# A change to a kernel

A Trainium2 kernel in raw Bass. Each change is traced through the code before it is run; then its result is given, and at the end why.

## The inputs

The reference program's inputs, by name, type and shape:

~~~text
x: float32 [8, 256, 256]
ctx_1024: float32 [8, 256, 256]
L0_xattn_Wq: float32 [256, 256]
L0_xattn_bq: float32 [256]
L0_xattn_Wk: float32 [256, 256]
L0_xattn_bk: float32 [256]
L0_xattn_Wv: float32 [256, 256]
L0_xattn_bv: float32 [256]
L0_xattn_Wo: float32 [256, 256]
L0_xattn_bo: float32 [256]
L0_ffn_router_w1: float32 [256, 128]
L0_ffn_router_w2: float32 [128, 16]
L0_ffn_w1: float32 [16, 256, 512]
L0_ffn_w2: float32 [16, 256, 512]
L0_ffn_w3: float32 [16, 512, 256]
L1_xattn_Wq: float32 [1024, 256]
L1_xattn_bq: float32 [1024]
L1_xattn_Wk: float32 [1024, 256]
L1_xattn_bk: float32 [1024]
L1_xattn_Wv: float32 [1024, 256]
L1_xattn_bv: float32 [1024]
L1_xattn_Wo: float32 [256, 1024]
L1_ffn_router_w: float32 [8, 256]
L1_ffn_w1: float32 [256, 3072]
L1_ffn_w2: float32 [3072, 256]
L2_ffn_ln_gamma: float32 [256]
L2_ffn_ln_beta: float32 [256]
L2_ffn_fc1_q: int32 [256, 1024]
L2_ffn_fc1_scales: float32 [2, 1024]
L2_ffn_fc1_bias: float32 [1024]
L2_ffn_fc2_q: int32 [1024, 256]
L2_ffn_fc2_scales: float32 [8, 256]
L2_ffn_fc2_bias: float32 [256]
L3_xattn_in_proj_weight: float32 [768, 256]
L3_xattn_in_proj_bias: float32 [768]
L3_xattn_out_proj_weight: float32 [256, 256]
L3_xattn_out_proj_bias: float32 [256]
L3_ffn_weight: float32 [256, 256]
L3_ffn_bias: float32 [256]
~~~

## The kernel

This version passes the check below. Parts that the changes do not touch are left out, as marked.

~~~python
from contextlib import ExitStack
import concourse.bass as bass
from concourse import mybir
P = 128
F32 = mybir.dt.float32
F32R = mybir.dt.float32r
I32 = mybir.dt.int32
U32 = mybir.dt.uint32
ALU = mybir.AluOpType
ACT = mybir.ActivationFunctionType
AX = mybir.AxisListType
B, S, D = 8, 256, 256
TILES = B * S // P
KC = D // P
TB = S // P
EPS = 1e-5
BANK = 512
def first(n):
    return isinstance(n, int) and n == 0
def after(engine, sem, n):
    if not (isinstance(n, int) and n <= 0):
        engine.wait_ge(sem, n)
# ... lines 23 to 26 left out
        last = nc.vector.bn_stats(buf.stats[:, j, :], src[:, tile0 + j, :])
# ... lines 28 to 31 left out
        last = nc.vector.bn_aggr(buf.mv[:, j, :], buf.stats[:, j, :])
# ... lines 33 to 35 left out
def norm_rstd(nc, pool, chip, sem, buf, n, count):
    pool.wait_ge(sem["veps"], count + 1)
    nc.gpsimd.tensor_tensor(buf.rstd[:, 0:n], buf.veps[:, 0:n], chip.minus_half[:, 0:n], ALU.pow).then_inc(sem["rstd"], 1)
def norm_apply(nc, dve, src, sem, buf, tile0, n, count, out, sem_out):
    dve.wait_ge(sem["rstd"], count + 1)
    for j in range(n):
        last = nc.vector.tensor_scalar(out[:, j, :], src[:, tile0 + j, :], buf.mv[:, j, 0:1], buf.rstd[:, j:j + 1],
                                       ALU.subtract, ALU.mult)
# ... lines 44 to 58 left out
def norm_buffers(nc, ctx, stage, n):
    buf = Bufs()
    buf.stats = ctx.enter_context(nc.sbuf_tensor(f"{stage}_stats", [P, n, 6], F32))
    buf.mv = ctx.enter_context(nc.sbuf_tensor(f"{stage}_mv", [P, n, 2], F32))
    buf.veps = ctx.enter_context(nc.sbuf_tensor(f"{stage}_veps", [P, n], F32))
    buf.rstd = ctx.enter_context(nc.sbuf_tensor(f"{stage}_rstd", [P, n], F32))
    return buf
def head_attention(nc, chip, stage, w, prefetch):
    H, HD = 16, 64
    SCALE = HD ** -0.5
    E = H * HD
    NCH = E // P
    HPC = P // HD
    NU = NCH * TB
    NB = 2
    NPROB = 4
    NPB = 3
    LAG = 3
    VSTEP = P + HD
    CPR = BANK // S
    NKQ = NCH // CPR
    NV = TB * E // BANK
    STEP = {"hT": 6, ("k", 0): 7, ("q", 0): 8, ("k", 1): 9, ("q", 1): 10, ("k", 2): 11, ("v", 0): 12, ("q", 2): 13, ("v", 1): 14,
            ("k", 3): 15, ("q", 3): NU, ("v", 2): NU + LAG, ("v", 3): NU + LAG + 1}
# ... lines 83 to 94 left out
    def rounds_at(s, b, more, delay=0):
        if first(b):
            own = [name for name in rounds if name in FIRST_STEP and FIRST_STEP[name] + delay == s]
        else:
            own = [name for name in rounds if STEP[name] + delay == NU + s]
        return [(name, b) for name in own] + [(name, b + 1) for name in rounds if more and STEP[name] + delay == s]
    with ExitStack() as ctx:
        def sb(name, shape, dt=F32):
            return ctx.enter_context(nc.sbuf_tensor(f"{stage}_{name}", shape, dt))
        def pb(name, shape):
            return ctx.enter_context(nc.psum_tensor(f"{stage}_{name}", shape, F32))
        nb = norm_buffers(nc, ctx, stage, TB)
        hn = sb("hn", [P, TB, D])
        hT_hi, hT_lo = sb("hT_hi", [P, KC, S], F32R), sb("hT_lo", [P, KC, S], F32R)
        ctxT = sb("ctxT", [P, KC, S])
        ctx_hi, ctx_lo = sb("ctx_hi", [P, KC, S], F32R), sb("ctx_lo", [P, KC, S], F32R)
        k_hi = sb("k_hi", [P, H, S], F32R)
        k_lo = sb("k_lo", [P, H, S], F32R)
        q2 = sb("q2", [P, H, S], F32R)
        vb = sb("vb", [P, TB, (NCH - 1) * HPC * P + HPC * VSTEP])
        prob = sb("prob", [P, NPROB, 2, S])
        probT = sb("probT", [P, 2, KC, 2, S])
        oT = sb("oT", [P, NCH, TB, P])
        nmax = sb("nmax", [P, NPROB, 2])
        rsum = sb("rsum", [P, NPROB, 2])
        rinv = sb("rinv", [P, NPROB, 2])
        ps_score = [pb(f"score{i}", [P, 2, S]) for i in range(NB)]
        ps_T = [pb(f"T{i}", [P, KC, 2, P]) for i in range(2)]
        ps_o = pb("o", [P, S])
# ... lines 124 to 130 stand in the diff
        def projected(f, name):
            r = rounds.index(name)
            return proj[r % NPB], f * PER[r % NPB] + r // NPB + 1
        def consumed(f, name):
            if name == "hT":
                return sem["hT_lo"], f + 1
            what, i = name
            if what == "v":
                return sem["vb"], f * NV + i + 1
            return sem[what + "_lo"], f * NCH + (i + 1) * CPR
        block = ctx.enter_context(nc.Block())
        @block.sync
        def _(sp):
            def context(f):
                if not first(f):
                    sp.wait_ge(sem["ctx_lo"], f)
                for kc in range(KC):
                    sp.dma_start(ctxT[:, kc, :], chip.ctxT_dram[kc * P:(kc + 1) * P, bass.ds(f * S, S)]).then_inc(sem["ctx"], 16)
            tiles = chip.x_rows.rearrange("(t p) d -> p t d", p=P)
            context(0)
            sp.dma_start(chip.x[:, 0:TB, :], tiles[:, 0:TB, :]).then_inc(sem["x"], 16)
            sp.dma_start(chip.x[:, TB:TILES, :], tiles[:, TB:TILES, :]).then_inc(sem["x_rest"], 16)
            context(1)
            n = prefetch.beside(sp, sem["wload"])
            with sp.Fori(2, B) as f:
                context(f)
            sp.wait_ge(sem["vb"], B * NV)
            n += prefetch.behind(sp, sem["wload"])
            sp.wait_ge(sem["wload"], 16 * n)
        @block.tensor
        def _(pe):
            def claim(f, name):
# ... lines 163 to 165 left out
                elif not first(f):
                    last_of_bank = rounds[r::NPB][-1]
                    pe.wait_ge(*consumed(f - 1, last_of_bank))
                    if r == OUT:
                        after(pe, sem["xadd"], f - 1)
                return ps_p[r % NPB]
            def front(f, name):
                if name == "hT":
                    pe.wait_ge(sem["hn"], f + 1)
                else:
                    if first(f) and name[1] == 0:
# ... lines 177 to 188 left out
                elif name[0] == "v":
# ... lines 190 to 193 left out
                                                start=(n == 0), stop=(n == len(passes) - 1))
                else:
                    hi, lo = (ctx_hi, ctx_lo) if name[0] == "k" else (hT_hi, hT_lo)
                    passes = [(wt, x, kc) for wt, x in ((W_hi, hi), (W_hi, lo), (W_lo, hi)) for kc in range(KC)]
                    for o in range(CPR):
                        c = name[1] * CPR + o
                        for n, (wt, x, kc) in enumerate(passes):
                            last = nc.tensor.matmul(ps[:, o * S:(o + 1) * S], wt[:, kc, c * P:(c + 1) * P], x[:, kc, :],
                                                    start=(n == 0), stop=(n == len(passes) - 1))
                last.then_inc(projected(f, name)[0], 1)
            def scores(b, u):
                c, hh, qt = unit(u)
                if qt == 0:
                    pe.wait_ge(sem["k_lo"], b * NCH + c + 1)
                    pe.wait_ge(sem["k_copy"], b * H + hh[1] + 1)
                    pe.wait_ge(sem["q_lo"], b * NCH + c + 1)
                after(pe, sem["prob"], b * NU + u + 1 - NB)
                for i in range(2):
                    q = q2[:, hh[i], qt * P:(qt + 1) * P]
                    nc.tensor.matmul(ps_score[u % NB][:, i, :], q, k_hi[:, hh[i], :], start=True, stop=False)
# ... lines 214 to 222 stand in the diff
            def weighted_values(b, c):
                if c % (NCH // 2) == 0:
                    pe.wait_ge(sem["vb"], b * NV + (1 if c == 0 else 2) * TB)
                pe.wait_ge(sem["probT"], b * NU + TB * (c + 1))
                after(pe, sem["oT"], b * NCH + c)
                for kc in range(KC):
                    for i in range(2):
                        at = (2 * c + i) * P + i * HD
                        last = nc.tensor.matmul(ps_o[i * HD:(i + 1) * HD, :], vb[:, kc, at:at + HD], probT[:, c % 2, kc, i, :],
                                                start=(kc == 0), stop=(kc == KC - 1))
                last.then_inc(sem["pv"], 1)
            def output(b):
                pe.wait_ge(sem["oT"], (b + 1) * NCH)
                held = rounds[OUT::NPB][-1]
                pe.wait_ge(*consumed(b + 1 if not isinstance(b, int) or b < B - 1 else b, held))
                after(pe, sem["xadd"], b)
                for qt in range(TB):
                    for c in range(NCH):
                        last = nc.tensor.matmul(ps_p[OUT][:, qt * D:(qt + 1) * D], oT[:, c, qt, :], w.WoT[:, c, :],
                                                start=(c == 0), stop=(c == NCH - 1))
                last.then_inc(sem["out"], 1)
            def batch(b, more):
                for s in range(NU):
                    scores(b, s)
                    if s >= LAG:
                        transposes(b, s - LAG)
                    elif not first(b):
                        transposes(b - 1, NU + s - LAG)
                    if s == OUT_STEP and not first(b):
                        output(b - 1)
                    if s > LAG and (s - LAG) % TB == 0:
                        weighted_values(b, (s - LAG) // TB - 1)
                    elif s <= LAG and (NU + s - LAG) % TB == 0 and not first(b):
                        weighted_values(b - 1, (NU + s - LAG) // TB - 1)
                    for name, f in rounds_at(s, b, more):
                        front(f, name)
# ... lines 259 to 261 left out
            batch(0, True)
            with pe.Fori(1, B - 1) as b:
                batch(b, True)
            batch(B - 1, False)
            for u in range(NU - LAG, NU + 1):
                if u < NU:
# ... lines 268 to 272 left out
        def _(dve):
            def weights_low(what):
                W, W_hi, W_lo = weights[what]
                dve.wait_ge(sem["w_hi"], SPLIT.index(what) + 1)
                if what == "q":
                    nc.vector.tensor_scalar(w.bq, w.bq, SCALE, None, ALU.mult).then_inc(sem["bq"], 1)
                    nc.vector.scalar_tensor_tensor(W_lo, W, SCALE, W_hi.bitcast(F32), ALU.mult, ALU.subtract).then_inc(sem["w_lo"], 1)
# ... lines 280 to 288 left out
            def low_part(what, f, c):
                if c % CPR == 0:
                    dve.wait_ge(sem[what + "_hi"], f * NCH + c + CPR)
                k, o = rounds.index((what, c // CPR)) % NPB, c % CPR
# ... lines 293 to 298 left out
            def place_v(f, i):
                if first(f) and i == 0:
# ... lines 301 to 303 left out
                for c in range(BANK // P):
                    at = half * BANK + c * P
                    to = at // P * HPC * P
                    last = nc.vector.tensor_tensor(
                        vb[:, j, to:to + HPC * VSTEP].rearrange("p (h s) -> p h s", s=VSTEP)[:, :, 0:HD],
                        ps_p[k][:, c * P:(c + 1) * P].rearrange("p (h d) -> p h d", d=HD),
                        w.bv[:, at:at + P].rearrange("p (h d) -> p h d", d=HD), ALU.add)
                last.then_inc(sem["vb"], 1)
            def read_round(f, name):
                if name == "hT":
                    hT_low(f)
                elif name[0] == "v":
                    place_v(f, name[1])
                else:
                    for c in range(name[1] * CPR, (name[1] + 1) * CPR):
                        low_part(name[0], f, c)
            def largest(b, u):
                dve.wait_ge(sem["score"], b * NU + u + 1)
                nc.vector.tensor_reduce(nmax[:, u % NPROB, :], ps_score[u % NB][:, :, :], AX.X, ALU.max, negate=True).then_inc(sem["nmax"], 1)
            def normalise(b, u):
# ... lines 324 to 332 stand in the diff
                nc.vector.tensor_tensor(xt, xt, ps_p[OUT][:, :].rearrange("p (j d) -> p j d", j=TB), ALU.add).then_inc(sem["xadd"], 1)
            def batch(b, more):
                for s in range(NU):
                    largest(b, s)
                    for name, f in rounds_at(s, b, more, delay=1):
                        read_round(f, name)
                    if s >= 1:
                        normalise(b, s - 1)
                    elif not first(b):
                        normalise(b - 1, NU - 1)
                    if more and s == 0:
                        if first(b):
                            dve.wait_ge(sem["x_rest"], 16)
                        norm_stats(nc, dve, chip.x, sem, nb, (b + 1) * TB, TB, b + 1)
                    if more and s == 2:
                        norm_apply(nc, dve, chip.x, sem, nb, (b + 1) * TB, TB, b + 1, hn, sem["hn"])
                    if s == OUT_STEP + 1 and not first(b):
                        add(b - 1)
                    if more and s == CTX_STEP:
                        context_low(b + 1)
            weights_low("k")
            dve.wait_ge(sem["x"], 16)
            norm_stats(nc, dve, chip.x, sem, nb, 0, TB, 0)
            norm_apply(nc, dve, chip.x, sem, nb, 0, TB, 0, hn, sem["hn"])
# ... lines 357 to 362 left out
            batch(0, True)
            with dve.Fori(1, B - 1) as b:
                batch(b, True)
            batch(B - 1, False)
            normalise(B - 1, NU - 1)
            add(B - 1)
        @block.scalar
        def _(act):
# ... lines 371 to 376 left out
            def context_high(f):
                act.wait_ge(sem["ctx"], 16 * KC * (f + 1))
                if not first(f):
# ... lines 380 to 384 left out
            def high_part(what, f, c):
                act.wait_ge(*projected(f, (what, c // CPR)))
                if what == "q" and first(f) and c == 0:
                    act.wait_ge(sem["bq"], 1)
                k, o = rounds.index((what, c // CPR)) % NPB, c % CPR
# ... lines 390 to 394 left out
            def read_round(f, name):
                if name == "hT":
                    hT_high(f)
                elif name[0] in "kq":
                    for c in range(name[1] * CPR, (name[1] + 1) * CPR):
                        high_part(name[0], f, c)
            def exponentials(b, u):
                act.wait_ge(sem["nmax"], b * NU + u + 1)
                for i in range(2):
                    last = nc.scalar.activation(prob[:, u % NPROB, i, :], ps_score[u % NB][:, i, :], ACT.Exp,
                                                bias=nmax[:, u % NPROB, i:i + 1], accum_out=rsum[:, u % NPROB, i:i + 1])
                last.then_inc(sem["prob"], 1)
            def keep_probT(b, u):
                c, hh, qt = unit(u)
                act.wait_ge(sem["T"], b * NU + u + 1)
                if qt == 0:
                    after(act, sem["pv"], b * NCH + c - 1)
                nc.scalar.copy(probT[:, c % 2, :, :, qt * P:(qt + 1) * P], ps_T[u % 2][:, :, :, :]).then_inc(sem["probT"], 1)
            def keep_output(b, c):
                act.wait_ge(sem["pv"], b * NCH + c + 1)
                nc.scalar.copy(oT[:, c, :, :], ps_o[:, :].rearrange("p (q s) -> p q s", q=TB)).then_inc(sem["oT"], 1)
            def batch(b, more):
                for s in range(NU):
                    for name, f in rounds_at(s, b, more, delay=1):
                        read_round(f, name)
                    if s >= LAG:
                        keep_probT(b, s - LAG)
                    elif not first(b):
                        keep_probT(b - 1, NU + s - LAG)
                    exponentials(b, s)
                    if s > LAG and (s - LAG) % TB == 0:
                        keep_output(b, (s - LAG) // TB - 1)
                    elif s <= LAG and (NU + s - LAG) % TB == 0 and not first(b):
                        keep_output(b - 1, (NU + s - LAG) // TB - 1)
                    if more and s == CTX_STEP:
                        context_high(b + 1)
            weights_high("k")
            context_high(0)
            weights_high("q")
            act.wait_ge(sem["zeros"], 1)
            for h in range(2):
                own, other = rows(h)
                last = nc.scalar.copy(k_lo[other, :, :].rearrange("p (c h) s -> p c h s", h=2)[:, :, h, :],
                                      vb[other, 0, 0:NCH * S].rearrange("p (c s) -> p c s", s=S))
            last.then_inc(sem["zeros"], 1)
            for name in early:
                read_round(0, name)
            weights_high("v")
            batch(0, True)
            with act.Fori(1, B - 1) as b:
                batch(b, True)
            batch(B - 1, False)
            for u in range(NU - LAG, NU + 1):
                if u < NU:
                    keep_probT(B - 1, u)
                if u % TB == 0:
                    keep_output(B - 1, u // TB - 1)
# ... lines 452 to 458 stand in the diff
                        own, other = rows(h)
                        nc.gpsimd.tensor_tensor(k_hi[other, h, :], k_hi[own, h, :].bitcast(F32), k_lo[own, h ^ 1, :].bitcast(F32),
                                                ALU.add).then_inc(sem["k_copy"], 1)
                        pool.wait_ge(sem["k_copy"], f * H + h + 1)
            nc.gpsimd.memset(vb[:, :, :], 0.0).then_inc(sem["zeros"], 1)
            norm_rstd(nc, pool, chip, sem, nb, TB, 0)
# ... lines 465 to 477 stand in the diff
    E = H * HD
    NCH = E // P
    NPAIR = H // 2
    NT = B * NPAIR
    PPU = 4
    NUNIT = NT // PPU
    UPB = NPAIR // PPU
    PPG = 2
    NG = NT // PPG
    GPB = NPAIR // PPG
    RING = 4
    NPT = 4
    NO = 4
    NV = 3
    NPROJ = 3
    LAG = 7
    HALF = 64
    K1, K2 = 3 * HD, 3 * HD + 2
    STRIP = 2 * HD
    STATS, APPLY, CTX = -14, -13, -9
# ... lines 498 to 519 left out
    def rounds_at(s):
        return [(kind, n) for at, o, kind, n in EVENTS if at == s]
# ... lines 522 to 524 left out
    with ExitStack() as ctx:
        def sb(name, shape, dt=F32):
            return ctx.enter_context(nc.sbuf_tensor(f"{stage}_{name}", shape, dt))
        def pb(name, shape):
            return ctx.enter_context(nc.psum_tensor(f"{stage}_{name}", shape, F32))
        nb = norm_buffers(nc, ctx, stage, TB)
# ... lines 531 to 536 left out
        k_hi, k_lo, q_hi, q_lo = (sb(n, [P, NCH, S], F32R) for n in ("k_hi", "k_lo", "q_hi", "q_lo"))
        qa, ka = (sb(n, [P, RING, PPU, S], F32R) for n in ("qa", "ka"))
        vb = sb("vb", [P, NV, TB, H, STRIP])
        probT = sb("probT", [P, NPT, 2, KC, S])
        osb = sb("osb", [P, NO, S])
        on = sb("on", [P, 2, TB, P])
        oT = sb("oT", [P, NCH, TB, P])
        nmax = sb("nmax", [P, 2, TB, 2 * PPU])
        m_hi, m_lo = (sb(n, [2 * PPU, 2, S], F32R) for n in ("m_hi", "m_lo"))
        rinv = sb("rinv", [P, 2, 2 * TB * PPU])
# ... lines 547 to 554 left out
        sem = stage_semaphores(nc, chip, stage,
                               "stats aggr veps rstd hn ones bq W_hi W_lo ctx ctx_hi ctx_lo xbias wload late x_next x_rest "
                               "hTp qp kp vp mTp OTp BTp outp hT_hi hT_lo q_hi q_lo k_hi k_lo vb m_hi m_lo rinv on oT xadd "
                               "score nmax st exp pv osb qrow0 qrow1 qrow2 qrow3 krow0 krow1 krow2 krow3 mrow0 mrow1"
                               + (" l_stats l_aggr l_veps l_rstd l_hn amax qscale iscale v grid unit low big t_ up upp step rows_ "
                                  "XTp linp kept l_xbias l_xadd stored" if linear else ""))
        l_sem = {name: sem["l_" + name] for name in "stats aggr veps rstd hn".split()} if linear else None
        projected = {"hT": "hTp", "q": "qp", "k": "kp", "v": "vp", "mT": "mTp", "OT": "OTp", "BT": "BTp", "out": "outp", "XT": "XTp", "lin": "linp"}
        consumed = {"hT": "hT_lo", "q": "q_lo", "k": "k_lo", "v": "vb", "mT": "m_lo", "OT": "on", "BT": "oT", "out": "xadd", "XT": "kept", "lin": "l_xadd"}
# ... lines 564 to 572 left out
        def _(sp):
# ... lines 574 to 577 left out
            def place(kind, u):
                f, c = divmod(u, UPB)
                hi, lo, to = (q_hi, q_lo, qa) if kind == "q" else (k_hi, k_lo, ka)
# ... lines 581 to 609 left out
        def _(pe):
            def project(kind, n):
# ... lines 612 to 620 left out
                elif kind in "qkv":
# ... lines 622 to 636 left out
                elif kind == "mT":
                    pe.wait_ge(sem["nmax"], 2 * PPU * (n + 1))
                    for qt in range(TB):
                        last = nc.tensor.transpose(ps[0:2 * PPU, qt * P:(qt + 1) * P], nmax[:, n % 2, qt, :], chip.ident[:, :])
                elif kind == "OT":
# ... lines 642 to 646 left out
                elif kind == "BT":
                    pe.wait_ge(sem["on"], n + 1)
                    for qt in range(TB):
                        last = nc.tensor.transpose(ps[:, qt * P:(qt + 1) * P], on[:, n % 2, qt, :], chip.ident[:, :])
                elif kind == "XT":
# ... lines 652 to 655 left out
                elif kind == "lin":
# ... lines 657 to 660 left out
                else:
                    if n == 0 and late:
                        pe.wait_ge(sem["late"], 16 * len(late))
                    pe.wait_ge(sem["oT"], NCH * (n + 1))
                    for qt in range(TB):
                        for c in range(NCH):
                            last = nc.tensor.matmul(ps[:, qt * D:(qt + 1) * D], oT[:, c, qt, :], w.WoT[:, c, :], start=(c == 0), stop=(c == NCH - 1))
                last.then_inc(sem[projected[kind]], 1)
            def scores_and_shifted(T, t, i):
                o = 1 - i
                now, behind = 0 <= T < NT, 0 <= t < NT
                if now:
# ... lines 673 to 676 left out
                    if T > 0:
                        pe.wait_ge(sem["nmax"], 2 * (T - 1) + i + 1)
# ... lines 679 to 693 left out
                if now:
                    last_s.then_inc(sem["score"], 1)
                if behind:
                    last_t.then_inc(sem["st"], 1)
            def weighted_values(n):
                f, g = divmod(n, GPB)
                if g == 0:
                    pe.wait_ge(sem["vb"], f + 1)
                pe.wait_ge(sem["exp"], 2 * PPG * (n + 1))
                after(pe, sem["osb"], n)
                for kc in range(KC):
                    for r in range(2 * PPG):
                        last = nc.tensor.matmul(ps_o[r * STRIP:(r + 1) * STRIP, :], vb[:, f % NV, kc, 4 * g + r, :],
                                                probT[:, (PPG * n + r // 2) % NPT, r % 2, kc, :], start=(kc == 0), stop=(kc == KC - 1))
                last.then_inc(sem["pv"], 1)
            for T in range(FIRST, LAST):
                t = T - LAG
                scores_and_shifted(T, t, 0)
                for this in rounds_at(T):
# ... lines 713 to 717 left out
        def _(dve):
            def weights_low(kind):
                W, hi, lo = weights[kind]
                dve.wait_ge(sem["W_hi"], "kqv".index(kind) + 1)
                if kind == "q":
                    nc.vector.tensor_scalar(w.bq, w.bq, SCALE, None, ALU.mult).then_inc(sem["bq"], 1)
                    nc.vector.scalar_tensor_tensor(lo, W, SCALE, hi[:, :, :].bitcast(F32), ALU.mult, ALU.subtract).then_inc(sem["W_lo"], 1)
# ... lines 725 to 730 left out
            def low_part(kind, f):
                lo, hi, bias = (k_lo, k_hi, w.bk) if kind == "k" else (q_lo, q_hi, w.bq)
# ... lines 733 to 736 left out
                for c in range(NCH):
# ... lines 738 to 745 left out
            def normalise(u):
                dve.wait_ge(sem["OTp"], u + 1)
                heads = bank("OT", u)[:, :].rearrange("p (n s) -> p n s", s=STRIP)
                nc.vector.reciprocal(rinv[:, u % 2, :], heads[:, :, HD]).then_inc(sem["rinv"], 1)
                after(dve, sem["BTp"], u - 1)
                dve.wait_ge(sem["rinv"], u + 1)
                nc.vector.tensor_tensor(on[:, u % 2, :, :].rearrange("p q (h d) -> p (q h) d", d=HD), heads[:, :, 0:HD],
                                        rinv[:, u % 2, :].unsqueeze(2).to_broadcast([P, 2 * TB * PPU, HD]), ALU.mult).then_inc(sem["on"], 1)
            def largest(t, i):
# ... lines 755 to 757 left out
                dve.wait_ge(sem["score"], 2 * t + i + 1)
                nc.vector.tensor_reduce(nmax[:, u % 2, :, i * PPU + j], ps_s[i][:, :, :], AX.X, ALU.max, negate=True).then_inc(sem["nmax"], 1)
            def add(b):
# ... lines 761 to 764 left out
                nc.vector.tensor_tensor(xt, xt, bank("out", b)[:, :].rearrange("p (j d) -> p j d", j=TB), ALU.add).then_inc(sem["xadd"], 1)
            def read_round(kind, n):
                if kind == "hT":
                    hT_low(n)
                elif kind in "qk":
                    low_part(kind, n)
                elif kind == "mT":
                    maxima_low(n)
                elif kind == "OT":
                    normalise(n)
                elif kind == "out":
                    add(n)
                elif kind == "lin":
# ... lines 778 to 783 left out
            def quantise(i, k):
                src = (linear.W if i == 0 else l_hn[:, :, :]).rearrange("p j (n k) -> p j n k", k=BLOCK)
                blocks = lambda ap: ap.rearrange("p (j n) -> p j n", j=TB)
                if k == 0 and i > 0:
                    dve.wait_ge(sem["xadd"], i)
                    norm_stats(nc, dve, chip.x, l_sem, lb, (i - 1) * TB, TB, i - 1)
                elif k == 2 and i == B:
                    dve.wait_ge(sem["v"], i)
                    norm_apply(nc, dve, chip.x, l_sem, lb, (i - 1) * TB, TB, i - 1, l_hn, sem["l_hn"])
                elif k == 3:
                    if i == 0:
                        dve.wait_ge(sem["wload"], 32)
# ... lines 796 to 800 left out
                    nc.vector.tensor_scalar(qscale[:, :], amax[:, :], 1.0 / TOP, TINY, ALU.mult, ALU.max).then_inc(sem["qscale"], 1)
                elif k == 4:
# ... lines 803 to 805 left out
                    nc.vector.tensor_tensor(v[:, :, :].rearrange("p j (n k) -> p j n k", k=BLOCK), src,
                                            blocks(iscale[:, :]).unsqueeze(3).to_broadcast([P, TB, NBLK // TB, BLOCK]), ALU.mult).then_inc(sem["v"], 1)
                elif k == 5:
# ... lines 809 to 812 left out
                    nc.vector.tensor_scalar(grid[:, :, :], grid[:, :, :], 1.0, 1.0 / 8, ALU.max, ALU.mult).then_inc(sem["unit"], 1)
                elif k == 6:
                    dve.wait_ge(sem["unit"], i + 1)
                    nc.vector.scalar_tensor_tensor(low[:, :, :], grid[:, :, :], -0.5, v[:, :, :], ALU.mult, ALU.add).then_inc(sem["low"], 1)
                    dve.wait_ge(sem["low"], i + 1)
                    nc.vector.scalar_tensor_tensor(t_[:, :, :], grid[:, :, :], ROUND, low[:, :, :], ALU.mult, ALU.add).then_inc(sem["big"], 1)
                elif k == 7:
                    dve.wait_ge(sem["big"], i + 1)
                    nc.vector.scalar_tensor_tensor(t_[:, :, :], grid[:, :, :], -ROUND, t_[:, :, :], ALU.mult, ALU.add).then_inc(sem["t_"], 1)
                    dve.wait_ge(sem["t_"], i + 1)
                    nc.vector.tensor_tensor(up[:, :, :], t_[:, :, :], low[:, :, :], ALU.is_lt).then_inc(sem["up"], 1)
                elif k == 8 and i == B:
                    dve.wait_ge(sem["up"], i + 1)
                    nc.vector.tensor_tensor(up[:, :, :], up[:, :, :], grid[:, :, :], ALU.mult).then_inc(sem["upp"], 1)
# ... lines 827 to 830 left out
                    nc.vector.tensor_tensor(rows_[:, :, :].rearrange("p j (n k) -> p j n k", k=BLOCK), t_[:, :, :].rearrange("p j (n k) -> p j n k", k=BLOCK),
                                            blocks(qscale[:, :]).unsqueeze(3).to_broadcast([P, TB, NBLK // TB, BLOCK]), ALU.mult).then_inc(sem["rows_"], 1)
            for T in range(FIRST, LAST + 1):
                if 0 <= T < NT:
                    largest(T, 0)
                for this in rounds_at(T - 1):
# ... lines 837 to 843 left out
                for f in range(B):
                    if T == 8 * f + STATS:
                        if f == 1 and x_rest:
                            dve.wait_ge(sem["x_next"], 16)
                        if f == 2 and x_rest:
                            dve.wait_ge(sem["x_rest"], 16)
                        norm_stats(nc, dve, chip.x, sem, nb, f * TB, TB, f)
                    if T == 8 * f + APPLY:
                        after(dve, sem["hTp"], f)
                        norm_apply(nc, dve, chip.x, sem, nb, f * TB, TB, f, hn, sem["hn"])
# ... lines 854 to 859 left out
        def _(act):
# ... lines 861 to 874 left out
            def high_part(kind, f):
                hi, bias = (k_hi, w.bk) if kind == "k" else (q_hi, w.bq)
# ... lines 877 to 880 left out
                for c in range(NCH):
# ... lines 882 to 885 left out
            def keep_v(f):
# ... lines 887 to 889 left out
                after(act, sem["pv"], GPB * (f - NV + 1))
                nc.scalar.copy(vb[:, f % NV, :, :, 0:HD], bank("v", f)[:, :].rearrange("p (j h d) -> p j h d", j=TB, d=HD)).then_inc(sem["vb"], 1)
# ... lines 892 to 905 left out
            def keep_oT(u):
# ... lines 907 to 911 left out
                nc.scalar.activation(oT[:, c, :, :], bank("BT", u)[:, 0:S].rearrange("p (q s) -> p q s", q=TB), ACT.Identity,
                                     bias=w.bv[:, c:c + 1]).then_inc(sem["oT"], 1)
            def keep_output(n):
                act.wait_ge(sem["pv"], n + 1)
                after(act, sem["OTp"], (n - NO) // 2 + 1)
                nc.scalar.copy(osb[:, n % NO, :], ps_o[:, :]).then_inc(sem["osb"], 1)
            def exponentials(t, i):
                act.wait_ge(sem["st"], 2 * t + (1 - i) + 1)
                after(act, sem["pv"], (t - NPT) // PPG + 1)
                nc.scalar.activation(probT[:, t % NPT, i, :, :], ps_t[i][:, :, :], ACT.Exp).then_inc(sem["exp"], 1)
            def read_round(kind, n):
                if kind == "hT":
                    hT_high(n)
                elif kind in "qk":
                    high_part(kind, n)
                elif kind == "v":
                    keep_v(n)
                elif kind == "mT":
                    maxima_high(n)
                elif kind == "BT":
                    keep_oT(n)
                elif kind == "XT":
# ... lines 934 to 938 left out
            for dst, src in x_rest[:1]:
# ... lines 940 to 942 left out
            for dst, src in x_rest[1:]:
                act.dma_start(dst, src).then_inc(sem["x_rest"], 16)
            for T in range(FIRST, LAST + 1):
# ... lines 946 to 951 left out
                for this in rounds_at(T - 1):
# ... lines 953 to 958 left out
                for kind, n in rounds_at(T - 1):
# ... lines 960 to 965 left out
                for kind, n in rounds_at(T - 1):
                    if kind == "mT":
                        place_maxima(n, 1)
                if T == (STATS if linear else NPAIR):
                    loads = prefetch(act, sem["wload"])
            act.wait_ge(sem["wload"], 16 * loads)
        @block.gpsimd
        def _(pool):
# ... lines 974 to 985 left out
            def linear_norm(n):
                norm_rstd(nc, pool, chip, l_sem, lb, TB, n)
# ... lines 988 to 994 left out
            def linear_bias(n):
                pool.wait_ge(sem["l_hn"], n + 1)
                xt = chip.x[:, n * TB:(n + 1) * TB, :]
                nc.gpsimd.tensor_tensor(xt, xt, linear.bias.unsqueeze(1).to_broadcast([P, TB, D]), ALU.add).then_inc(sem["l_xbias"], 1)
            def scale_rows(i):
                pool.wait_ge(sem["up"], i + 1)
                nc.gpsimd.tensor_tensor(up[:, :, :], up[:, :, :], grid[:, :, :], ALU.mult).then_inc(sem["upp"], 1)
# ... lines 1002 to 1009 left out
            for T in range(FIRST, LAST + 1):
                for f in range(B):
                    if T == 8 * f + STATS:
                        norm_rstd(nc, pool, chip, sem, nb, TB, f)
# ... lines 1014 to 1017 left out
                if T == FIRST:
                    nc.gpsimd.memset(ka[:, :, :, :].bitcast(F32), 1.0).then_inc(sem["ones"], 1)
                    nc.gpsimd.memset(vb[:, :, :, :, :], 1.0).then_inc(sem["ones"], 1)
# ... lines 1021 to 1027 left out
def expert_choice_ffn(nc, chip, stage, w, prefetch):
    E, CAP, FF = 16, 64, 512
    RH = 128
    NF = FF // P
# ... lines 1032 to 1036 left out
    with ExitStack() as ctx:
        def sb(name, shape, dt=F32):
            return ctx.enter_context(nc.sbuf_tensor(f"{stage}_{name}", shape, dt))
        def pb(name, shape):
            return ctx.enter_context(nc.psum_tensor(f"{stage}_{name}", shape, F32))
        nb = norm_buffers(nc, ctx, stage, GT)
# ... lines 1043 to 1045 left out
        prob = sb("prob", [P, S])
        nmax = sb("nmax", [P, 1])
        rsum = sb("rsum", [P, 1])
        rinv = sb("rinv", [P, 1])
# ... lines 1050 to 1072 left out
        sem = stage_semaphores(nc, chip, stage,
                   "stats aggr veps rstd hn hTp hT hidden routerT logit top next nmax exp slotp slot "
                   "saved rows_due gathered0 gathered1 rowsTp rowsT up gate y y_hi y_lo rowsT_lo W_hi W_lo down weighted added wload raw")
# ... lines 1076 to 1082 left out
        def _(sp):
# ... lines 1084 to 1092 left out
            prefetch(sp, sem["wload"])
# ... lines 1094 to 1173 left out
        def _(dve):
            def choose():
# ... lines 1176 to 1181 left out
                nc.vector.tensor_reduce(nmax[:, :], ps_logit[:, 0, :], AX.X, ALU.max, negate=True).then_inc(sem["nmax"], 1)
# ... lines 1183 to 1217 left out
            def products(e, q, more):
                for f in range(NF):
# ... lines 1220 to 1222 left out
                    nc.vector.tensor_tensor(y[:, f % 2, :], gate[:, f % 2, :], ps_value[f % 2][:, :], ALU.mult).then_inc(sem["y"], 1)
# ... lines 1224 to 1246 left out
            with dve.Fori(0, GROUPS) as g:
                norm_stats(nc, dve, chip.x, sem, nb, g * GT, GT, g)
                norm_apply(nc, dve, chip.x, sem, nb, g * GT, GT, g, hn[:, bass.ds(g * GT, GT), :], sem["hn"])
# ... lines 1250 to 1258 left out
        def _(act):
# ... lines 1260 to 1301 left out
            act.wait_ge(sem["nmax"], 1)
            nc.scalar.activation(prob[:, :], ps_logit[:, 0, :], ACT.Exp, bias=nmax[:, :], accum_out=rsum[:, :]).then_inc(sem["exp"], 1)
# ... lines 1304 to 1309 left out
        def _(pool):
# ... lines 1311 to 1337 left out
            with pool.Fori(0, GROUPS) as g:
                norm_rstd(nc, pool, chip, sem, nb, GT, g)
# ... lines 1340 to 1351 left out
def context_attention(nc, chip, stage, prefetch):
    with ExitStack() as ctx:
        def sb(name, shape, dt=F32):
            return ctx.enter_context(nc.sbuf_tensor(f"{stage}_{name}", shape, dt))
        def pb(name, shape):
            return ctx.enter_context(nc.psum_tensor(f"{stage}_{name}", shape, F32))
        nb = norm_buffers(nc, ctx, stage, TB)
# ... lines 1359 to 1362 left out
        prob = sb("prob", [P, TB, S])
        probT = sb("probT", [P, KC, TB, P])
        nmax = sb("nmax", [P, TB])
        rsum = sb("rsum", [P, TB])
        rinv = sb("rinv", [P, TB])
# ... lines 1368 to 1371 left out
        sem = stage_semaphores(nc, chip, stage, "stats aggr veps rstd hn hTp hT score nmax prob T probT rinv out xadd ctxT ctxr wload")
        block = ctx.enter_context(nc.Block())
        @block.sync
        def _(sp):
# ... lines 1376 to 1385 left out
            prefetch(sp, sem["wload"])
        @block.tensor
        def _(pe):
# ... lines 1389 to 1395 left out
            def scores(f):
                pe.wait_ge(sem["ctxT"], 16 * KC * (f + 1))
                pe.wait_ge(sem["hT"], f + 1)
                after(pe, sem["prob"], f)
# ... lines 1400 to 1403 left out
                last.then_inc(sem["score"], 1)
            def transpose_prob(b):
                pe.wait_ge(sem["prob"], b + 1)
                after(pe, sem["probT"], b)
# ... lines 1408 to 1410 left out
                last.then_inc(sem["T"], 1)
            def values(b):
                pe.wait_ge(sem["ctxr"], 16 * (b + 1))
                pe.wait_ge(sem["probT"], b + 1)
                after(pe, sem["xadd"], b)
# ... lines 1416 to 1429 left out
        def _(dve):
            def stats(f):
                norm_stats(nc, dve, chip.x, sem, nb, f * TB, TB, f)
            def norm(f):
                after(dve, sem["hTp"], f)
                norm_apply(nc, dve, chip.x, sem, nb, f * TB, TB, f, hn, sem["hn"])
            def largest(f):
                dve.wait_ge(sem["score"], f + 1)
                nc.vector.tensor_reduce(nmax[:, :], ps_s[:, :, :], AX.X, ALU.max, negate=True).then_inc(sem["nmax"], 1)
            def add(b):
                dve.wait_ge(sem["prob"], b + 1)
                after(dve, sem["xadd"], b)
                nc.vector.reciprocal(rinv[:, :], rsum[:, :]).then_inc(sem["rinv"], 1)
                dve.wait_ge(sem["rinv"], b + 1)
# ... lines 1444 to 1447 left out
                last.then_inc(sem["xadd"], 1)
# ... lines 1449 to 1461 left out
        def _(act):
            def keep_hT(f):
                act.wait_ge(sem["hTp"], f + 1)
                after(act, sem["score"], f)
                nc.scalar.mul(hT[:, :, :], ps_h[:, :, :], float(D) ** -0.5).then_inc(sem["hT"], 1)
            def keep_prob(b):
                act.wait_ge(sem["nmax"], b + 1)
                after(act, sem["T"], b)
                after(act, sem["rinv"], b)
# ... lines 1471 to 1473 left out
                last.then_inc(sem["prob"], 1)
            def keep_probT(b):
                act.wait_ge(sem["T"], b + 1)
                nc.scalar.copy(probT[:, :, :, :], ps_T[:, :, :, :]).then_inc(sem["probT"], 1)
# ... lines 1478 to 1485 left out
        def _(pool):
            chip.sems.clear_last_stage(nc)
            with pool.Fori(0, B) as f:
                norm_rstd(nc, pool, chip, sem, nb, TB, f)
GT = 4
GN = GT * P
GROUPS = TILES // GT
def quantised_ffn(nc, chip, stage, w, prefetch):
    F = 1024
    NF = F // P
    with ExitStack() as ctx:
        def sb(name, shape, dt=F32):
            return ctx.enter_context(nc.sbuf_tensor(f"{stage}_{name}", shape, dt))
        def pb(name, shape):
            return ctx.enter_context(nc.psum_tensor(f"{stage}_{name}", shape, F32))
        na = norm_buffers(nc, ctx, stage + "a", GT)
        nb = norm_buffers(nc, ctx, stage + "b", GT)
# ... lines 1503 to 1515 left out
        sa = stage_semaphores(nc, chip, stage + "a", "stats aggr veps rstd h")
        sem = stage_semaphores(nc, chip, stage, "stats aggr veps rstd hn hTp hT hT_hi hT_lo dequant W_hi W_lo half_b2 up y y_hi y_lo down hb xres xadd wload")
# ... lines 1518 to 1521 left out
        def _(sp):
            prefetch(sp, sem["wload"])
        @block.tensor
        def _(pe):
# ... lines 1526 to 1541 left out
            def down(g):
                for t in range(GT):
                    if t % 2 == 0:
                        after(pe, sem["xadd"], g * 2 + t // 2 - 1)
# ... lines 1546 to 1566 left out
        def _(dve):
# ... lines 1568 to 1577 left out
            def norm_x(g):
# ... lines 1579 to 1581 left out
                norm_stats(nc, dve, h, sem, nb, 0, GT, g)
            def norm_h(g):
                after(dve, sem["hTp"], g * KC)
                norm_apply(nc, dve, h, sem, nb, 0, GT, g, hn, sem["hn"])
            def add(g):
                dve.wait_ge(sem["xres"], g + 1)
                for i in range(2):
                    dve.wait_ge(sem["down"], g * 2 + i + 1)
                    xt = chip.x[:, bass.ds(g * GT + 2 * i, 2), :]
                    nc.vector.scalar_tensor_tensor(xt, ps_z[i][:, :, :], 0.5, xt, ALU.mult, ALU.add).then_inc(sem["xadd"], 1)
            nc.vector.tensor_scalar(half_b2[:, :], w.b2, 0.5, None, ALU.mult).then_inc(sem["half_b2"], 1)
# ... lines 1593 to 1602 left out
            nc.vector.scalar_tensor_tensor(W[0][:, :, :], w.q1, -128.0, w.s1, ALU.add, ALU.mult).then_inc(sem["dequant"], 1)
# ... lines 1604 to 1606 left out
            nc.vector.scalar_tensor_tensor(W[1][:, :, :], w.q2, -128.0, w.s2, ALU.add, ALU.mult).then_inc(sem["dequant"], 1)
# ... lines 1608 to 1643 left out
        def _(pool):
            chip.sems.clear_last_stage(nc)
            pool.wait_ge(sem["half_b2"], 1)
            with pool.Fori(0, GROUPS) as g:
                norm_rstd(nc, pool, chip, sa, na, GT, g)
                norm_rstd(nc, pool, chip, sem, nb, GT, g)
                pool.wait_ge(sem["hn"], g + 1)
                nc.gpsimd.tensor_tensor(h[:, :, :], h[:, :, :], half_b2[:, :].unsqueeze(1).to_broadcast([P, GT, D]), ALU.add).then_inc(sem["hb"], 1)
# ... lines 1652 to 1654 left out
def top2_experts(nc, chip, stage, w):
    WIDTHS = [256] * 4 + [512] * 4
    E = len(WIDTHS)
    NF = [n // P for n in WIDTHS]
    F0 = [sum(NF[:e]) for e in range(E)]
    NCH = sum(NF)
    NU = 4
    with ExitStack() as ctx:
        def sb(name, shape, dt=F32):
            return ctx.enter_context(nc.sbuf_tensor(f"{stage}_{name}", shape, dt))
        def pb(name, shape):
            return ctx.enter_context(nc.psum_tensor(f"{stage}_{name}", shape, F32))
        nb = norm_buffers(nc, ctx, stage, GT)
# ... lines 1668 to 1673 left out
        score = sb("score", [P, GT, E])
# ... lines 1675 to 1688 left out
        sem = stage_semaphores(nc, chip, stage, "stats aggr veps rstd hn hTp hT zeros router route scoreT scorep score top weight up relu y y_hi y_lo W_hi W_lo hT_lo down xadd")
# ... lines 1690 to 1697 left out
        def _(pe):
            def transpose_h(g):
                pe.wait_ge(sem["hn"], g + 1)
                for kc in range(KC):
                    after(pe, (sem["scoreT"], sem["score"])[kc], g)
# ... lines 1703 to 1718 left out
            def up(g, e):
                if first(g):
                    pe.wait_ge(sem["W_lo"], e + 1)
                for c in range(F0[e], F0[e] + NF[e]):
                    after(pe, sem["relu"], g * NCH + c + 1 - NU)
# ... lines 1724 to 1728 left out
            def down(g, e):
                for t in range(GT):
                    if t % 2 == 0:
                        after(pe, sem["xadd"], (g * E + e) * 2 + t // 2 - 1)
                    for f in range(NF[e]):
                        if t == 0:
                            pe.wait_ge(sem["y_lo"], g * NCH + F0[e] + f + 1)
# ... lines 1736 to 1761 left out
        def _(dve):
            def norm(g):
                norm_stats(nc, dve, chip.x, sem, nb, g * GT, GT, g)
                after(dve, sem["hTp"], g * KC)
                norm_apply(nc, dve, chip.x, sem, nb, g * GT, GT, g, hn, sem["hn"])
            def choose(g, place):
# ... lines 1768 to 1775 left out
                if place == 0:
                    dve.wait_ge(sem["scorep"], g + 1)
                    nc.vector.tensor_copy(score[:, :, :], ps_h[1][:, :].rearrange("p (j e) -> p j e", j=GT)[:, :, 0:E]).then_inc(sem["score"], 1)
                    dve.wait_ge(sem["score"], g + 1)
# ... lines 1780 to 1797 left out
                nc.vector.tensor_tensor(key[:, :, :], onehot[1][:, :, :], spread(share[1][:, :]), ALU.mult).then_inc(sem["weight"], 1)
# ... lines 1799 to 1810 left out
            def low(g, e, c):
                dve.wait_ge(sem["y_hi"], g * NCH + c + 1)
                nc.vector.tensor_tensor(y_lo[:, e % 2, c - F0[e], :], y[:, c % NU, :], y_hi[:, e % 2, c - F0[e], :].bitcast(F32),
                                        ALU.subtract).then_inc(sem["y_lo"], 1)
            def square(g, e):
                if first(g) and e + 1 < E:
                    split_weights(e + 1)
                for c in range(F0[e], F0[e] + NF[e]):
                    dve.wait_ge(sem["relu"], g * NCH + c + 1)
                    nc.vector.tensor_tensor(y[:, c % NU, :], relu[:, c % NU, :], relu[:, c % NU, :], ALU.mult).then_inc(sem["y"], 1)
# ... lines 1821 to 1823 left out
            def add(g, e):
                for i in range(2):
# ... lines 1826 to 1829 left out
                    last.then_inc(sem["xadd"], 1)
# ... lines 1831 to 1856 left out
        def _(act):
            def front(g):
                for kc in range(KC):
                    act.wait_ge(sem["hTp"], g * KC + kc + 1)
                    after(act, sem["up"], g * NCH)
# ... lines 1862 to 1869 left out
            def high(g, e, c):
                act.wait_ge(sem["y"], g * NCH + c + 1)
                nc.scalar.copy(y_hi[:, e % 2, c - F0[e], :], y[:, c % NU, :]).then_inc(sem["y_hi"], 1)
            def rectify(g, e):
# ... lines 1874 to 1877 left out
                for c in range(F0[e], F0[e] + NF[e]):
                    act.wait_ge(sem["up"], g * NCH + c + 1)
                    after(act, sem["y_lo"], g * NCH + c + 1 - NU)
                    nc.scalar.activation(relu[:, c % NU, :], ps_u[c % NU][:, :], ACT.Relu).then_inc(sem["relu"], 1)
# ... lines 1882 to 1900 left out
        def _(pool):
            chip.sems.clear_last_stage(nc)
            nc.gpsimd.memset(scoreT[:, :], 0.0).then_inc(sem["zeros"], 1)
            with pool.Fori(0, GROUPS) as g:
                norm_rstd(nc, pool, chip, sem, nb, GT, g)
class Weights:
    pass
def load_heads(a, prefix, E, at, parts, high=None):
# ... lines 1909 to 1914 left out
    at = at[:, 3 * KC * E + n * D:]
# ... lines 1916 to 1930 left out
    def fetch(sp, sem, late=True):
# ... lines 1932 to 1962 left out
    at = at[:, 4 * words:]
# ... lines 1964 to 1972 left out
def load_top2(a, at, parts, high):
    w = Weights()
    NF = a["L1_W1"].shape[1] // P
# ... lines 1976 to 1983 left out
    at = at[:, KC * NF * P + NF * D:]
# ... lines 1985 to 2005 left out
def build(nc, a, out):
    with ExitStack() as ctx:
        def sb(name, shape, dt=F32):
            return ctx.enter_context(nc.sbuf_tensor(name, shape, dt))
# ... lines 2010 to 2012 left out
        chip = Chip()
        chip.sems = SemaphoreReuse()
        chip.x = sb("x_tok", [P, TILES, D])
        chip.ctxT_dram, chip.ctx_dram = a["ctxT"], a["ctx"]
        chip.experts_dram = a["L0_experts"]
        chip.x_rows = nc.dram_tensor("x_rows", (B * S, D), F32).ap()
        chip.h_rows = nc.dram_tensor("h_rows", (B * S, D), F32).ap()
        chip.ident = sb("ident", [P, P])
        chip.minus_half = sb("minus_half", [P, TILES])
# ... lines 2022 to 2104 left out
~~~

## The check

Each version is built for the chip and then run in the instruction-level simulator with its race detector on. The run must end, and the outputs must be finite and agree with the reference within bounds. A version can fail by a data race, a semaphore race, a deadlock, NaN or inf, wrong values, a read of memory that it has not written, or a refusal by the build. The simulator fills memory that was never written with NaN and refuses most reads of bytes that still belong to an earlier tile.

## Change 1, to the kernel above

~~~diff
--- before.py
+++ after.py
@@ -124,7 +124,7 @@
         ps_p = [pb(f"proj{i}", [P, BANK]) for i in range(NPB)]
         sem = stage_semaphores(nc, chip, stage,
                    "stats aggr veps rstd hn zeros proj0 proj1 proj2 out w_hi w_lo bq ctx ctx_hi ctx_lo hT_hi hT_lo k_hi k_copy k_lo "
-                   "q_hi q_lo vb score nmax prob rinv probn T probT pv oT xadd wload x x_rest")
+                   "q_hi q_lo vb score nmax prob rinv probn probn_pool T probT pv oT xadd wload x x_rest")
         weights = {"k": (w.WkT, w.Wk_hi, w.Wk_lo), "q": (w.WqT, w.Wq_hi, w.Wq_lo), "v": (w.WvT, w.Wv_hi, w.Wv_lo)}
         SPLIT = "kqv"
         proj = (sem["proj0"], sem["proj1"], sem["proj2"])
@@ -214,9 +214,9 @@
                     last = nc.tensor.matmul(ps_score[u % NB][:, i, :], q, k_lo[:, hh[i], :], start=False, stop=True)
                 last.then_inc(sem["score"], 1)
             def transposes(b, u):
-                pe.wait_ge(sem["probn"], b * NU + u + 1)
                 after(pe, sem["probT"], b * NU + u - 1)
                 for i in range(2):
+                    pe.wait_ge(sem[("probn", "probn_pool")[i]], b * NU + u + 1)
                     for kc in range(KC):
                         last = nc.tensor.transpose(ps_T[u % 2][:, kc, i, :], prob[:, u % NPROB, i, kc * P:(kc + 1) * P], chip.ident[:, :])
                 last.then_inc(sem["T"], 1)
@@ -324,9 +324,7 @@
                 dve.wait_ge(sem["prob"], b * NU + u + 1)
                 nc.vector.reciprocal(rinv[:, u % NPROB, :], rsum[:, u % NPROB, :]).then_inc(sem["rinv"], 1)
                 dve.wait_ge(sem["rinv"], b * NU + u + 1)
-                for i in range(2):
-                    last = nc.vector.tensor_scalar(prob[:, u % NPROB, i, :], prob[:, u % NPROB, i, :], rinv[:, u % NPROB, i:i + 1], None, ALU.mult)
-                last.then_inc(sem["probn"], 1)
+                nc.vector.tensor_scalar(prob[:, u % NPROB, 0, :], prob[:, u % NPROB, 0, :], rinv[:, u % NPROB, 0:1], None, ALU.mult).then_inc(sem["probn"], 1)
             def add(b):
                 dve.wait_ge(sem["out"], b + 1)
                 xt = chip.x[:, bass.ds(b * TB, TB), :]
@@ -452,7 +450,11 @@
         @block.gpsimd
         def _(pool):
             chip.sems.clear_last_stage(nc)
-            def copy_k(f, chunks=range(NCH)):
+            def normalise(b, u):
+                pool.wait_ge(sem["rinv"], b * NU + u + 1)
+                nc.gpsimd.tensor_tensor(prob[:, u % NPROB, 1, :], prob[:, u % NPROB, 1, :],
+                                        rinv[:, u % NPROB, 1:2].to_broadcast([P, S]), ALU.mult).then_inc(sem["probn_pool"], 1)
+            def copy_k(f, chunks):
                 for c in chunks:
                     pool.wait_ge(sem["k_hi"], f * NCH + c + 1)
                     for h in (2 * c, 2 * c + 1):
@@ -465,13 +467,24 @@
             pool.wait_ge(sem["zeros"], 2)
             pool.wait_ge(sem["rstd"], 1)
             copy_k(0, range(CPR))
-            norm_rstd(nc, pool, chip, sem, nb, TB, 1)
-            pool.wait_ge(sem["rstd"], 2)
-            copy_k(0, range(CPR, NCH))
-            copy_k(1)
-            with pool.Fori(2, B) as b:
-                norm_rstd(nc, pool, chip, sem, nb, TB, b)
-                copy_k(b)
+            def batch(b, more):
+                for s in range(NU):
+                    if s >= 1:
+                        normalise(b, s - 1)
+                    elif not first(b):
+                        normalise(b - 1, NU - 1)
+                    if more and s == 1:
+                        norm_rstd(nc, pool, chip, sem, nb, TB, b + 1)
+                        pool.wait_ge(sem["rstd"], b + 2)
+                    for name, f in rounds_at(s, b, more, delay=1):
+                        if name[0] == "k":
+                            after(pool, sem["probn_pool"], b * NU + s)
+                            copy_k(f, range(name[1] * CPR, (name[1] + 1) * CPR))
+            batch(0, True)
+            with pool.Fori(1, B - 1) as b:
+                batch(b, True)
+            batch(B - 1, False)
+            normalise(B - 1, NU - 1)
 def narrow_head_attention(nc, chip, stage, w, prefetch, late=(), x_rest=(), linear=None, out=None):
     H, HD = 16, 16
     SCALE = HD ** -0.5
~~~

### Trace

1. The hunks in order.
- Hunk 1 adds the semaphore `probn_pool`.
- Hunk 2, PE `transposes`: the wait on `probn` moves inside `for i`; i=0 waits on `probn`, i=1 on `probn_pool`, both at `b * NU + u + 1`. It touches `prob`, `ps_T`.
- Hunk 3, DVE `normalise`: only `prob[:, slot, 0, :]` is scaled; `probn` still rises once per unit.
- Hunk 4, Pool: a new `normalise` scales `prob[:, slot, 1, :]` by `rinv[:, slot, 1:2]` after `rinv`, and raises `probn_pool`; `copy_k` loses its default.
- Hunk 5, Pool: the tail becomes a `batch` loop that interleaves `normalise`, `norm_rstd` and `copy_k` by `rounds_at(s, b, more, delay=1)`.

2. Constants: E=1024, NCH=8, TB=2, NU=16, NPROB=4, LAG=3, CPR=2, NKQ=4. With delay 1, the k rounds of batch b+1 are read at s=8, 10, 12 for k0, k1, k2. For k3, STEP+1=16=NU+0, so it appears in `own` at s=0 of its own batch when that batch is not first. For batch 0, k1 to k3 come from `FIRST_STEP`, whose lines are left out; k0 is the early `copy_k(0, range(CPR))`.

3. Operand legality. `prob` and `rinv` are SBUF float32, so the Pool instruction has no PSUM operand. A broadcast second input on GpSimd also appears in `linear_bias`; here dim 0 steps one row and the free dim steps 0 over S=256, matching `prob[:, slot, 1, :]` of [128, 256]. `name[0] == "k"` on "hT" gives "h", which is harmless. No buffer grows.

4. Does Pool read `prob` and `rinv` after they are written? ACT raises `prob` on the last activation of `exponentials`; DVE waits `prob >= b*NU+u+1`, then the reciprocal raises `rinv`; Pool waits `rinv >= b*NU+u+1`. For unit 0: prob 1, rinv 1, Pool scales slot 0 half 1. The increment sits on the i=1 activation, the one that writes the half Pool reads. DVE touches half 0 and reads `rinv[..., 0:1]`, so the two engines write disjoint bytes.

5. Does PE read half 1 after Pool? `probn_pool` rises at s=1..15 for units 0..14, at s=0 of the next batch for unit 15, and `normalise(B - 1, NU - 1)` closes it at 128. The wait for unit g=b·16+u is g+1, the same count. Each half has its own wait before its transposes.

6. Can ACT overwrite `prob` slot u%4 while Pool still holds it? `exponentials(u+4)` comes after `keep_probT(u+1)` in the same step, which waits `T >= u+2`; T=u+1 was awaited one step before. T reaches u+1 only when the transposes of u complete, and those waited `probn_pool >= u+1`. Also `nmax(u+4)` follows `score(u+4)`, whose matmuls PE issues after `transposes(u)`. The Trainium skill, TensorE page, states matmuls complete in program order. The slot is free.

7. Can DVE overwrite `rinv` slot u%4 under Pool's read? The reciprocal for u+4 waits `prob >= u+5`, which follows the chain of step 6 back to `probn_pool >= u+1`. Across a batch boundary the global index behaves alike, since 16 is a multiple of 4. Ordered.

8. Neighbours on Pool. Consecutive normalises use different slots and each core keeps its own partitions. `norm_rstd` is followed by `wait rstd >= b + 2`: the count after `norm_rstd(..., b + 1)` is b+2, so b=0 gives 2, b=6 gives 8. Before `copy_k`, `after(pool, probn_pool, b*NU + s)` equals the normalises issued so far: at s=8 of b=0, 8; at s=0 of b=1, 16. Each copy waits for its own `k_copy`. At b=0, s=0 the count 0 is skipped. These self waits are met by Pool's own instructions.

9. Order of `k_copy` and `k_hi` counts. Copies for f=1 run k0 at s=8 (k_hi 9, 10; k_copy 17..20), k1 at s=10, k2 at s=12, k3 at s=0 of batch 1 (k_hi 15, 16; k_copy 29..32). The order is ascending, as in the removed `copy_k(1)`. In the last batch `more` is False and `own` still gives k3 of f=7 at s=0, ending at 128. For batch 0, ACT reads the rounds through the same `rounds_at(..., delay=1)`, so Pool's order equals ACT's `k_hi` order. Whether `FIRST_STEP` holds k1 to k3 is left out; the STEP values of k1 to k3 and `early` suggest nothing printed against it, and the change leaves only k0 outside the loop.

10. Removed waits. The old tail had `rstd >= 2` after the second `norm_rstd` and the waits inside `norm_rstd` and `copy_k`; all return. The copies now run at or later than before, never earlier than their `k_hi` wait, so the write to `k_hi[other, h]` stays behind ACT's write of that chunk, which itself follows the previous batch's scores. PE still waits `k_copy >= b*H + hh[1] + 1`.

11. Deadlock through `copy_k`? At Pool step s, the copy waits ACT's `high_part` at ACT step s, which waits the projection PE issues at step s−1. PE step s−1 needs `probn_pool` for unit s−4, issued at Pool step s−3. No cycle. PE needs k3 of batch b at unit 12, and Pool copies it at s=0; k0 of b+1 is needed at step 0 of b+1 and copied at s=8 of b. In batch 0, chunk pair i is needed at PE step 4i and copied at `FIRST_STEP`+1; ACT must already deliver it at that step before `exponentials`, and Pool's `normalise(s − 1)` ahead of it needs `rinv(s − 1)`, hence `score(s − 1)` and, on DVE, `largest(s)` first, so `score(s)`. DVE's `low_part` at step s has the same `largest(s)` ahead of it and feeds `k_lo`, which `scores` waits for on the same line group. So any schedule where `k_lo` arrives in time has `FIRST_STEP`+1 < 4i, and Pool meets it too.

12. One subtlety: DVE step s runs `read_round` before `normalise(s − 1)`. Does `low_part` wait on `k_copy`? Lines 293 to 298 are left out. If it waited on copies of the same round, Pool's `normalise(s − 1)` would wait on DVE in a cycle. The copy reads `k_lo[own, h ^ 1]`, the zeroed half (`zeros`), and the printed `low_part` waits only on `k_hi`.

13. Deadlock through `norm_rstd` at s=1? Pool waits `veps >= b+2`, raised by DVE `norm_stats` at its s=0, after `normalise(b−1, 15)`; DVE step 0 needs only `score(0)`, whose transposes wait concerns unit 12 of the prior batch. DVE `norm_apply` at s=2 waits `rstd >= b+2`; Pool reaches it after `normalise(b, 0)`, needing DVE step 1. DVE step 1 precedes step 2. The rewrite of `rstd` follows `veps`, as before.

14. Weighing. Counts of `probn_pool`, `k_copy` and `rstd` match their waits on first, middle and last trips, and no wait cycle appears in the printed lines. The riskiest new access is Pool's in-place write of `prob[:, u % NPROB, 1, :]`, closed by `pool.wait_ge(sem["rinv"], ...)` before it and `pe.wait_ge(sem[("probn", "probn_pool")[i]], ...)` after it. The remaining doubts lie in unprinted lines and in loop registers on Pool. The version should pass.

Verdict before the run: it passes the check (chance of passing: 80 in 100).

### Result

The version passed the check. It also gave the right result on a Trainium2 chip.

## Why change 1 passed

A near version failed with a data race:

~~~text
RaceCondition: Serialization hazard (Pool instruction with Q7 core 4 writing SBUF partitions 64-79 then Pool instruction with Q7 core 0 writing SBUF partitions 64-79): the earlier instruction is Pool instruction #217 and engine Pool is only synchronized with Pool instructions through #216 when the current instruction issues; two Q7 cores both reading, or both writing, the same 16 SBUF partitions at the same time can corrupt data and hang the Pool engine (seen on trn2 hardware). Make the Pool engine wait for the earlier instruction's completion before it issues the current one.
Earlier instruction:
[cut]
~~~

From that version to this one:

~~~diff
--- before.py
+++ after.py
@@ -479,4 +479,5 @@
                     for name, f in rounds_at(s, b, more, delay=1):
                         if name[0] == "k":
+                            after(pool, sem["probn_pool"], b * NU + s)
                             copy_k(f, range(name[1] * CPR, (name[1] + 1) * CPR))
             batch(0, True)
~~~

The weakest place is the new adjacency on Pool. `normalise` writes `prob[:, u % NPROB, 1, :]` on all 128 partitions, each Q7 core on its own 16. `copy_k` then writes `k_hi[other, h, :]` from `k_hi[own, h, :]`, across the halves. The Trainium skill, GPSIMD Engine Reference, states that consecutive Pool instructions are no barrier between cores; the rule that decides comes from the message: two cores may not both write the same 16 partitions at once, and no byte need be shared.

`after(pool, sem["probn_pool"], b * NU + s)` closes it: the count equals the normalises issued so far (8 at s=8 of b=0, 16 at s=0 of b=1), so the last has completed. Without it the run reported core 4, then core 0, writing partitions 64-79, with Pool synchronized through #216 but not #217. The pair is a `normalise` and the first copy behind it: the added wait is on `probn_pool`, which only `normalise` raises, every other Pool write ahead of a copy already had its own wait, and a write by core 0 to 64-79 is a cross-half copy. `wait_ge(sem["k_hi"], ...)` waits for ACT's write of the chunk, not for that `normalise`. In the original, the copies follow a wait on `rstd` after `norm_rstd` outside the loop, and each copy waits on `k_copy`. The near version on a chip: not run.

The trace in hindsight. The pass was forecast for partly the wrong reason. Step 8 counted the `probn_pool` wait correctly (8, 16) but treated it only as a satisfiable self wait, never as the guard between a full-partition write and a cross-half copy; step 14 named `prob` as riskiest instead. Step 13 is false in "DVE step 0 needs only `score(0)`": before `norm_stats`, DVE also runs `read_round` for k3 from b=1 onward, which waits on `k_hi`, and at b=0 it waits on `x_rest`; its "unit 12 of the prior batch" holds only from b=1 onward. Steps 9, 11 and 12 rested on left-out lines (`FIRST_STEP`, `low_part`), step 10 on unprinted ordering of ACT's `k_hi` write. The pass settles those, the loop-register doubt, and the `low_part` cycle.

To carry over. When a change puts a new GpSimd instruction directly before one whose operands start at a different partition, check for a wait on the earlier instruction's completion semaphore between them, even if the two touch different tensors.
